# A change to a kernel

A Trainium2 kernel in Tile for eight cores. Each change is traced through the code before it is run; then its result is given, and at the end why.

## The inputs

From the reference program:

~~~python
kernel_name = 'mk_adaln_d1_jaxref_r4_fb3e24'
~~~

The reference program's inputs, by name, type and shape, before any split over the cores:

~~~text
L0_attn_x: bfloat16 [1, 2048, 512]
L0_attn_Wqkv_w: bfloat16 [1536, 512]
L0_attn_Wqkv_b: bfloat16 [1536]
L0_ffn_gate_w: bfloat16 [32, 512]
L0_ffn_Wg: bfloat16 [32, 512, 192]
L0_ffn_Wu: bfloat16 [32, 512, 192]
L0_ffn_Wd: bfloat16 [32, 192, 512]
L0_ffn_cWg: bfloat16 [16, 512, 128]
L0_ffn_cWu: bfloat16 [16, 512, 128]
L0_ffn_cWd: bfloat16 [16, 128, 512]
L0_c: bfloat16 [1, 512]
L0_wmod: bfloat16 [512, 3072]
~~~

## The kernel

This version passes the check below. Parts that the changes do not touch are left out, as marked.

~~~python
import numpy as np
# ... lines 2 to 8 stand in the diff
AF = mybir.ActivationFunctionType
ALU = mybir.AluOpType
AX = mybir.AxisListType
PSUM = bass.MemoryType.PSUM
GROUPS = [list(range(8))]
T = 2048
NT = 16
HD = 32
# ... lines 17 to 23 stand in the diff
def _tables():
    inv = 1.0 / 10000.0 ** (np.arange(0, 32, 2, dtype=np.float32) / 32)
    fr = np.outer(inv, np.arange(T, dtype=np.float32))
    cos, sin = np.cos(fr), np.sin(fr)
    c = np.concatenate([cos] * 8, 0).astype(np.float16)
    s = np.concatenate([-sin, sin] * 4, 0).astype(np.float16)
    return np.stack([c, s], 1)
def _bconst():
    bf = ml_dtypes.bfloat16
    ident = np.eye(128)
# ... lines 34 to 36 left out
    iota = np.tile(np.arange(1, CAP + 1), (128, 1))
    return np.concatenate([ident, tri, ones, causal, iota], 1).astype(bf)
def _hconst():
    ident = np.eye(128)
# ... lines 41 to 44 left out
    return np.concatenate([ident, perm], 1).astype(np.float16)
def kernel(tc, ins, outs):
# ... lines 47 to 50 left out
    gate_d = ins["L0_ffn_gate_w"]
    Wg_d, Wu_d, Wd_d = ins["L0_ffn_Wg"], ins["L0_ffn_Wu"], ins["L0_ffn_Wd"]
    cWg_d, cWu_d, cWd_d = ins["L0_ffn_cWg"], ins["L0_ffn_cWu"], ins["L0_ffn_cWd"]
    c_d, wmod_d = ins["L0_c"], ins["L0_wmod"]
    out_d = outs[0]
    cs_t = nc.inline_tensor(_tables(), name="k_cs")
    bc_t = nc.inline_tensor(_bconst(), name="k_bc")
    hc_t = nc.inline_tensor(_hconst(), name="k_hc")
    wmr = wmod_d.rearrange("(j p) m -> p j m", p=128)
# ... lines 60 to 66 stand in the diff
        iota = bc[:, 512:512 + CAP]
        identh, perm = hc[:, 0:128], hc[:, 128:256]
        xo = cp.tile([128, 2, 512], BF, name="xo")
        OT = cp.tile([64, T], HF, name="OT")
        recv = [cp.tile([64, 8, 128], HF, name=f"recv{t}") for t in range(2)]
        x1 = [cp.tile([128, 512], F32, name=f"x1_{t}") for t in range(2)]
        hb = [cp.tile([128, 512], HF, name=f"hb{t}") for t in range(2)]
        posm = [cp.tile([128, 32], BF, name=f"posm{t}") for t in range(2)]
        mk = [cp.tile([128, 32], BF, name=f"mk{t}") for t in range(2)]
        cw = [cp.tile([128, 32], F32, name=f"cw{t}") for t in range(2)]
        gbr = cp.tile([128, 512], F32, name="gbr")
        cbr = cp.tile([128, 512], HF, name="cbr")
        sbr = cp.tile([128, 512], HF, name="sbr")
        gat = cp.tile([128, 64], F32, name="gat")
        GA = cp.tile([64, 8, 2, 32], HF, name="GA")
# ... lines 82 to 109 stand in the diff
        aw = pa_cm.__enter__()
        if True:
            a1_cm = tc.tile_pool(name="att1", bufs=1)
            ap = a1_cm.__enter__()
            c_sb = ap.tile([128, 4], BF, name="c_sb")
            wq = ap.tile([128, 2, 512], BF, name="wq", tag="wq")
            bq = ap.tile([128, 2], BF, name="bq")
            cs0 = ap.tile([128, 2, 512], HF, name="cs0")
            cs1 = ap.tile([128, 2, 1536], HF, name="cs1")
            wga = ap.tile([128, 4, 64], BF, name="wga")
            gw = ap.tile([32, 512], BF, name="gw")
            KZ = aw.tile([128, T], HF, name="KZ", bufs=1)
            QZ = [aw.tile([128, T], HF, name=f"QZ{h}", bufs=1) for h in range(2)]
            VA = aw.tile([128, NT, 2, 33], BF, name="VA", bufs=1)
# ... lines 124 to 126 left out
            for z in (KZ, QZ[0], QZ[1]):
                nc.vector.memset(z[:], 0.0)
            nc.scalar.dma_start(out=c_sb[:], in_=c_d[0, :].rearrange("(j p) -> p j", p=128))
            nc.scalar.dma_start(out=hc[:], in_=hc_t[:, :])
            xr = x_d[0].rearrange("(t q) e -> q t e", t=2)
            for t in range(2):
                nc.sync.dma_start(out=xo[:, t, :], in_=xr[bass.ds(pid * 128, 128), t, :])
            wm_s = [ap.tile([128, 4, 512], BF, name=f"wm{m}", tag=f"wm{m}") for m in range(2)]
# ... lines 135 to 145 stand in the diff
                nc.gpsimd.dma_start(out=bq[64 * k:64 * k + 64, 0:1], in_=br[k, bass.ds(pidp * 64, 64), :])
            nc.gpsimd.dma_start(out=bq[0:64, 1:2], in_=br[2, bass.ds(pidp * 64, 64), :])
            nc.sync.dma_start(out=wga[:], in_=wmr[:, :, bass.ds(pid * 64 + 1024, 64)])
# ... lines 149 to 157 stand in the diff
            nc.vector.tensor_scalar(ex[:], ex[:], 1.0, None, ALU.add)
            nc.vector.reciprocal(ex[:], ex[:])
            nc.vector.tensor_tensor(sc[:], cf[:], ex[:], ALU.mult)
# ... lines 161 to 167 stand in the diff
            mv = [ap.tile([128, 2], F32, name=f"mv{t}") for t in range(2)]
            rstd = [ap.tile([128, 1], F32, name=f"rstd{t}") for t in range(2)]
            for t in range(2):
                nc.vector.bn_stats(st[t][:], xo[:, t, :])
                nc.vector.bn_aggr(mv[t][:], st[t][:])
                nc.vector.tensor_scalar(rstd[t][:], mv[t][:, 1:2], EPS, None, ALU.add)
                nc.gpsimd.tensor_tensor(rstd[t][:], rstd[t][:], negh[:, 0:1], ALU.pow)
            for t in range(2):
                xn = ap.tile([128, 512], HF, name="xn", tag="q1", bufs=2)
                nc.vector.tensor_scalar(xn[:], xo[:, t, :], mv[t][:, 0:1], rstd[t][:, 0:1], ALU.subtract, ALU.mult)
                pt = ps.tile([128, 4, 128], HF, name="pt", tag="pp", bufs=3)
                for j in range(4):
                    nc.tensor.transpose(pt[:, j, :], xn[:, j * 128:(j + 1) * 128], identh)
                if t == 0:
# ... lines 182 to 187 stand in the diff
            for j in range(8):
                nc.tensor.matmul(pmx[:], scrow[:, j, :], wmx[:, j % 4, :], start=(j == 0), stop=(j == 7))
            nc.vector.tensor_copy(mloc[:], pmx[:])
            with tc.collective(replica_groups=GROUPS, shared_outs=[xall[0][:], xall[1][:], mall[:]], sems=3) as cc:
                sems = cc.sems
                parts = [(xall[t][:].rearrange("p r j f -> p r (j f)"), xm[t][:].rearrange("p j f -> p (j f)")) for t in range(2)]
                parts.append((mall[:], mloc[:]))
                incs = [cc.remote_dma_broadcast_einops(o_, i_, remote_sem=sems[k], repeat="R p f -> S p R f")
                        for k, (o_, i_) in enumerate(parts)]
                for k, dst in enumerate((xall[0], xall[1], mall)):
                    cc.wait_inc(sems[k], incs[k], acquire=[dst[:]])
            wT = ap.tile([128, 4, 192], BF, name="wT")
            pt = ps.tile([128, 4, 256], BF, name="ptw", tag="pp", bufs=3)
            for j in range(4):
                nc.tensor.transpose(pt[:, j, 0:128], wq[:, 0, j * 128:(j + 1) * 128], ident)
                nc.tensor.transpose(pt[:, j, 128:192], wq[0:64, 1, j * 128:(j + 1) * 128], ident[0:64, 0:64])
            nc.scalar.copy(wT[:], pt[:, :, 0:192])
            pm = ps.tile([128, 8], F32, name="pm", tag="pp", bufs=3)
            n = 0
            for m in range(8):
                for j in range(4):
                    nc.tensor.matmul(pm[:, m:m + 1], wm_s[m // 4][:, j, (m % 4) * 128:(m % 4) * 128 + 128], scb[:, 0, j:j + 1],
                                     start=(n == 0), stop=(j == 3), skip_group_check=True)
                    n += 1
            sa = ap.tile([128, 4], HF, name="sa")
            ca1 = ap.tile([128, 4], F32, name="ca1")
            nc.vector.tensor_copy(sa[:], pm[:, 0:4])
            nc.vector.tensor_scalar(ca1[:], pm[:, 4:8], 1.0, None, ALU.add)
            ws = ap.tile([128, 4, 192], HF, name="ws")
            for j in range(4):
                nc.vector.tensor_scalar(ws[:, j, :], wT[:, j, :], ca1[:, j:j + 1], None, ALU.mult)
            pb = ps.tile([128, 2], F32, name="pb", tag="pp", bufs=3)
            for j in range(4):
                nc.tensor.matmul(pb[:, 0:1], wT[:, j, 0:128], sa[:, j:j + 1], start=(j == 0), stop=(j == 3), skip_group_check=True)
            for j in range(4):
                nc.tensor.matmul(pb[0:64, 1:2], wT[:, j, 128:192], sa[:, j:j + 1], start=False, stop=(j == 3), skip_group_check=True)
            bqk = ap.tile([128, 1], F32, name="bqk")
# ... lines 225 to 233 stand in the diff
                tab = cs0 if ch == 0 else cs1
                ts = slice(0, 512) if ch == 0 else slice(512 * ch - 512, 512 * ch)
                v = {}
                def pa_():
                    p1 = ps.tile([128, 512], F32, name="p1", tag="pp", bufs=3)
                    for j in range(4):
                        nc.tensor.matmul(p1[:], ws[:, j, 0:128], xall[t][:, r0:r0 + 4, j, :], start=(j == 0), stop=(j == 3))
                    v["q1"] = q1 = ap.tile([128, 512], HF, name="q1", tag="q1", bufs=2)
                    if ch == 0:
                        nc.scalar.activation(q1[:], p1[:], AF.Identity, bias=bqk[:, 0:1])
                    else:
                        nc.vector.tensor_scalar(q1[:], p1[:], bqk[:, 0:1], None, ALU.add)
                def pb_():
                    q1 = v["q1"]
                    p2 = ps.tile([128, 512], F32, name="p2", tag="pp", bufs=3)
                    nc.tensor.matmul(p2[:], perm, q1[:], start=True, stop=True)
                    t1 = ap.tile([128, 512], HF, name="t1", tag="t1", bufs=2)
                    t2 = ap.tile([128, 512], HF, name="t2", tag="t2", bufs=2)
                    nc.vector.tensor_tensor(t1[:], q1[:], tab[:, 0, ts], ALU.mult)
                    nc.vector.tensor_tensor(t2[:], p2[:], tab[:, 1, ts], ALU.mult)
                    nc.vector.tensor_tensor(KZ[0:64, sl], t1[64:128, :], t2[64:128, :], ALU.add)
                    for h in range(2):
                        hs = slice(32 * h, 32 * h + 32)
                        nc.vector.tensor_tensor(QZ[h][hs, sl], t1[hs, :], t2[hs, :], ALU.add)
                def pc_(half):
                    if half == 0:
                        v["pv"] = ps.tile([128, 4, 64], F32, name="pv", tag="pp", bufs=3)
                    pv = v["pv"]
                    for i in (2 * half, 2 * half + 1):
                        for j in range(4):
                            nc.tensor.matmul(pv[:, i, :], xall[t][:, r0 + i, j, :], ws[:, j, 128:192],
                                             start=(i == 0 and j == 0), stop=(j == 3), skip_group_check=True)
                    if half == 1:
                        cp_ = nc.scalar.copy if ch == 0 else nc.vector.tensor_copy
                        cp_(VA[:, 4 * ch:4 * ch + 4, :, 0:32], pv[:].rearrange("p i (h d) -> p i h d", h=2))
# ... lines 269 to 271 left out
            def score(c, kt):
                lo = max(0, kt - 4 * c)
                n0 = lo * 128
                S = ps.tile([128, 2, 512], F32, name="S", tag="S", bufs=2)
                diag = kt >= 4 * c
                for h in range(2):
                    nc.tensor.matmul(S[:, h, n0:512], KZ[:, kt * 128:(kt + 1) * 128],
                                     QZ[h][:, 512 * c + n0:512 * c + 512], start=True, stop=not diag, skip_group_check=True)
                if diag:
                    for h in range(2):
                        nc.tensor.matmul(S[:, h, n0:n0 + 128], ident, causal, start=False, stop=True, skip_group_check=True)
                Pt = aw.tile([128, 2, 512], BF, name="Pt", tag="Pt", bufs=5)
                nc.scalar.activation(Pt[:, :, n0:512], S[:, :, n0:512], AF.Exp, scale=SCALE)
                pend.append((c, kt, Pt, lo))
            def av():
                c, kt, Pt, lo = pend.pop(0)
                if kt == 0:
                    Os[c] = ps.tile([128, 4, 2, 33], F32, name="O", tag="O", bufs=1)
                O = Os[c]
                for qt in range(lo, 4):
                    for h in range(2):
                        nc.tensor.matmul(O[:, qt, h, :], Pt[:, h, qt * 128:(qt + 1) * 128], VA[:, kt, h, :],
                                         start=(kt == 0 and qt == 0 and h == 0), stop=(kt == 4 * c + qt), skip_group_check=True)
                if kt == 4 * c + 3:
                    finish(c)
            def finish(c):
                O = Os[c]
                rc = aw.tile([128, 4, 2], F32, name="rc", tag="rc")
                nc.vector.reciprocal(rc[:], O[:, :, :, 32])
                On = aw.tile([128, 4, 2, 32], HF, name="On", tag="On")
                nc.vector.tensor_tensor(On[:], O[:, :, :, 0:32], rc[:].unsqueeze(3).to_broadcast([128, 4, 2, 32]), ALU.mult)
                po = ps.tile([64, 4, 128], HF, name="po", tag="pp", bufs=3)
                for qt in range(4):
                    nc.tensor.transpose(po[:, qt, :], On[:, qt, :, :].rearrange("p h d -> p (h d)"), identh)
                nc.vector.tensor_scalar(OT[:, 512 * c:512 * c + 512], po[:].rearrange("p a b -> p (a b)"),
                                        bv_c[:, 0:1], ga_c[:, 0:1], ALU.add, ALU.mult)
            def clamp(dst, src, np_, n):
                sgn = ap.tile([128, n], F32, name=f"sgn{n}", tag=f"sgn{n}", bufs=1)
                nc.vector.tensor_scalar(sgn[0:np_, :], src, 0.0, 2.0, ALU.is_ge, ALU.mult)
                nc.vector.tensor_scalar(sgn[0:np_, :], sgn[0:np_, :], -1.0, None, ALU.add)
                nc.vector.tensor_tensor(dst, src, sgn[0:np_, :], ALU.mult)
                nc.vector.scalar_tensor_tensor(dst, dst, 0.25, sgn[0:np_, :], ALU.max, ALU.mult)
            def mods_ga():
                pg = ps.tile([64, 1], F32, name="pga", tag="pp", bufs=3)
                for j in range(8):
                    nc.tensor.matmul(pg[:], wga[:, j % 4, :], scb[:, j // 4, j % 4:j % 4 + 1], start=(j == 0), stop=(j == 7))
                clamp(ga_c[:], pg[:], 64, 1)
            def load_late(poke):
# ... lines 320 to 326 stand in the diff
            onesf = ap.tile([32, 128], F32, name="onesf", tag="wq")
            gh = ap.tile([32, 2, 512], HF, name="gh", tag="wm1")
            red = ap.tile([32, 2], F32, name="red")
            dg = ap.tile([32, 64], F32, name="dg")
            def mods2cb():
                nc.gpsimd.memset(onesf[:], 1.0)
                nc.gpsimd.tensor_scalar(cbr[:], cb_r, 1.0, None, ALU.add)
                nc.gpsimd.tensor_copy(sbr[:], sb_r)
                nc.vector.scalar_tensor_tensor(gwp[:], cb_r[0:32, :], 1.0, gw[:], ALU.add, ALU.mult)
                nc.vector.tensor_copy(gh[:, 0, :], gwp[:])
                nc.vector.tensor_tensor(gh[:, 1, :], gwp[:], gh[:, 0, :], ALU.subtract)
                nc.vector.tensor_reduce(red[:, 0:1], gwp[:], AX.X, ALU.add)
            def mods2sb():
                gws = ap.tile([128, 512], F32, name="gws", tag="sgn512")
                nc.vector.tensor_tensor(gws[0:32, :], sb_r[0:32, :], gw[:], ALU.mult)
                nc.vector.tensor_reduce(red[:, 1:2], gws[0:32, :], AX.X, ALU.add)
            def mods2gb():
                clamp(gbr[:], gb_r, 128, 512)
            def mods2g():
                for k in range(2):
                    nc.vector.tensor_scalar(dg[:, 32 * k:32 * k + 32], bc[0:32, 0:32], red[:, k:k + 1], None, ALU.mult)
                pg = ps.tile([128, 64], F32, name="pgs", tag="pp", bufs=3)
                nc.tensor.matmul(pg[:], onesf[:], dg[:], start=True, stop=True)
                nc.vector.tensor_copy(gat[:], pg[:])
                pga = ps.tile([64, 8, 2, 32], HF, name="pgA", tag="pp", bufs=3)
                for s in range(8):
                    for k in range(2):
                        nc.tensor.transpose(pga[:, s, k, :], gh[:, k, 64 * s:64 * s + 64], identh[0:32, 0:32])
                nc.vector.tensor_copy(GA[:], pga[:])
                pgx = ps.tile([128, 4, 2, 32], HF, name="pgX", tag="pp", bufs=3)
                for j in range(4):
                    for k in range(2):
                        nc.tensor.transpose(pgx[:, j, k, :], gh[:, k, 128 * j:128 * j + 128], identh[0:32, 0:32])
                nc.vector.tensor_copy(GX[:], pgx[:])
            def mods2x(t):
                px = ps.tile([128, 4, 128], BF, name="px", tag="pp", bufs=3)
                for j in range(4):
                    nc.tensor.transpose(px[:, j, :], xo[:, t, 128 * j:128 * j + 128], ident)
                nc.vector.tensor_copy(xoT[:, t], px[:])
            rt = {}
            def route_pre(t):
                pl = ps.tile([128, 32], F32, name="pl", tag="pp", bufs=3)
                for n in range(8):
                    nc.tensor.matmul(pl[:], xoT[:, t, n // 2, :], GX[:, n // 2, n % 2, :], start=(n == 0), stop=False)
                rt[t] = pl
                rt[t, "pa"] = pa = ps.tile([128, 512], F32, name="pa", tag="pp", bufs=3)
                nc.tensor.matmul(pa[:], ident, xo[:, t, :], start=True, stop=False, skip_group_check=True)
            def route(t):
                pl = rt[t]
                pa = rt[t, "pa"]
                for s in range(8):
                    nc.tensor.matmul(pa[:, 64 * s:64 * s + 64], recv[t][:, s, :], identh[0:64, 0:64],
# ... lines 379 to 390 stand in the diff
                nc.vector.tensor_scalar(nmr[:], mv2[:, 0:1], rs[:, 0:1], -1.0, ALU.mult, ALU.mult)
                u = aw.tile([128, 32], F32, name="u", tag="u")
                lg = aw.tile([128, 32], F32, name="lg", tag="lg")
                nc.vector.scalar_tensor_tensor(u[:], gat[:, 0:32], nmr[:, 0:1], gat[:, 32:64], ALU.mult, ALU.add)
                nc.vector.scalar_tensor_tensor(lg[:], pl[:], rs[:, 0:1], u[:], ALU.mult, ALU.add)
                m8 = aw.tile([128, 8], F32, name="m8", tag="m8")
                nc.vector.max(m8[:], lg[:])
                nc.vector.tensor_scalar(mk[t][:], lg[:], m8[:, 3:4], None, ALU.is_ge)
# ... lines 399 to 401 left out
                nc.vector.tensor_scalar(nm[:], m8[:, 0:1], -1.0, None, ALU.mult)
                nc.scalar.activation(ee[:], lg[:], AF.Exp, bias=nm[:, 0:1])
                rt[t] = (ee, sm)
                pp = ps.tile([128, 32], F32, name="ppos", tag="pp", bufs=3)
                nc.tensor.matmul(pp[:], tri, mk[t][:], start=True, stop=(t == 0))
                if t == 1:
                    nc.tensor.matmul(pp[:], ones, mk[0][:], start=False, stop=True)
                xn2 = aw.tile([128, 512], HF, name="xn2", tag="xn2")
                if t == 0:
                    nc.gpsimd.tensor_scalar(xn2[:], x1[t][:], rs[:, 0:1], nmr[:, 0:1], ALU.mult, ALU.add)
                else:
                    nc.scalar.activation(xn2[:], x1[t][:], AF.Identity, scale=rs[:, 0:1], bias=nmr[:, 0:1])
                nc.vector.scalar_tensor_tensor(posm[t][:], pp[:], 1.0, mk[t][:], ALU.add, ALU.mult)
                onehot(0, t)
                nc.vector.tensor_tensor(xn2[:], xn2[:], cbr[:], ALU.mult)
                nc.vector.tensor_tensor(hb[t][:], xn2[:], sbr[:], ALU.add)
            def weights(t):
                ee, sm = rt[t]
                nc.vector.scalar_tensor_tensor(ee[:], ee[:], 1.0, mk[t][:], ALU.mult, ALU.mult, accum_out=sm[:])
                nc.vector.reciprocal(sm[:], sm[:])
                nc.vector.tensor_scalar(cw[t][:], ee[:], sm[:, 0:1], None, ALU.mult)
            def onehot(q, t):
                nc.vector.tensor_tensor(G[q][t][:], iota.unsqueeze(1).to_broadcast([128, 8, CAP]),
                                        posm[t][:, 8 * q:8 * q + 8].unsqueeze(2).to_broadcast([128, 8, CAP]), ALU.is_equal)
# ... lines 426 to 442 stand in the diff
                score(*steps[i])
                for f in hooks.get(i, []):
                    f()
                if len(pend) > LAG:
                    done = pend[0][0:2]
                    av()
                    if done == (1, 7):
# ... lines 450 to 519 stand in the diff
                for k in range(2):
# ... lines 521 to 615 stand in the diff
~~~

## The check

Each version is built for the chip and then run in the instruction-level simulator with its race detector on. The run must end, and the outputs must be finite and agree with the reference within bounds. A version can fail by a data race, a semaphore race, a deadlock, NaN or inf, wrong values, a read of memory that it has not written, or a refusal by the build. The simulator fills memory that was never written with NaN and refuses most reads of bytes that still belong to an earlier tile. Tile gives a tile its slot at its first write; tiles of one tag take their slots in the order in which the code first writes them, while other ready work may be reordered; a deadlock over slots is found when the kernel is built.

## Change 1, to the kernel above

~~~diff
--- before.py
+++ after.py
@@ -2,7 +2,9 @@
 import ml_dtypes
 import concourse.bass as bass
 from concourse import mybir
-from concourse.kernels.custom_comms.mesh import tile_mesh_allgather_device, tile_mesh_alltoall_device
+from concourse.kernels.custom_comms.mesh import tile_mesh_alltoall_device
+from concourse.libnrt import PhysicalAddress
+from concourse.replica_groups import CoreAddress, get_dma_mask_from_physical, logical_to_physical_core_id
 BF = mybir.dt.bfloat16
 HF = mybir.dt.float16
 F32 = mybir.dt.float32
@@ -17,7 +19,7 @@
 EPS = 1e-5
 CAP = 64
 NP = 16
-WB = 7
+NB = 11
 SCALE = float(1.0 / np.sqrt(32))
 def input_shard_spec():
     return {}
@@ -60,7 +62,7 @@
     pid = nc.sync.partition_id()
     pidp = nc.gpsimd.partition_id()
     with tc.tile_pool(name="consts", bufs=1) as cp, \
-            tc.tile_pool(name="wts", bufs=WB) as wp:
+            tc.tile_pool(name="wts", bufs=NB) as wp:
         bc = cp.tile([128, 4 * 128 + CAP], BF, name="bc")
         hc = cp.tile([128, 256], HF, name="hc")
         ident, tri, ones, causal = (bc[:, 128 * i:128 * i + 128] for i in range(4))
@@ -82,28 +84,32 @@
         GX = cp.tile([128, 4, 2, 32], HF, name="GX")
         xoT = cp.tile([128, 2, 4, 128], BF, name="xoT")
         negh = cp.tile([128, 2], F32, name="negh")
-        aL = [cp.tile([128, 2, 128], BF, name=f"aL{i}") for i in range(2)]
-        aR = [cp.tile([128, 128], BF, name=f"aR{i}") for i in range(2)]
         G = [[cp.tile([128, 8, CAP], BF, name=f"G{q}_{t}") for t in range(2)] for q in range(4)]
-        def load_pair(p, poke=None):
-            W = wp.tile([128, 6144], BF, name="W", tag="W")
+        def wslot(poke=None):
+            W = wp.tile([128, 4096], BF, name="W", tag="W")
             if poke is not None:
-                nc.gpsimd.tensor_copy(W[:, 0:6144:512], poke)
+                nc.gpsimd.tensor_copy(W[:, 0:4096:512], poke[:, 0:8])
+            return W
+        def load_up(p, poke=None):
+            W = wslot(poke)
             gu = W[:, 0:3072].rearrange("p (e k f) -> p e k f", e=2, k=2)
-            dm = W[:, 3072:4096].rearrange("p (e f) -> p e f", e=2)
-            dr = W[:, 4096:4608]
-            cgu = W[:, 4608:5632].rearrange("p (k f) -> p k f", k=2)
-            cd = W[:, 5632:6144]
+            cgu = W[:, 3072:4096].rearrange("p (k f) -> p k f", k=2)
             for k, s in ((0, Wg_d), (1, Wu_d)):
                 nc.sync.dma_start(out=gu[:, :, k, :], in_=s[2 * p:2 * p + 2].rearrange("e (p j) i -> p e (j i)", j=4))
             for k, s in ((0, cWg_d), (1, cWu_d)):
                 nc.sync.dma_start(out=cgu[:, k, :], in_=s[p].rearrange("(p j) i -> p (j i)", j=4))
-            nc.sync.dma_start(out=dm, in_=Wd_d[2 * p:2 * p + 2, 0:128, :].rearrange("e i h -> i e h"))
+            return dict(gu=gu.rearrange("p e k (j i) -> p e k j i", j=4), cgu=cgu.rearrange("p k (j i) -> p k j i", j=4))
+        def load_down(h, q):
+            W = wslot()
+            hs = slice(256 * h, 256 * h + 256)
+            dm = W[:, 0:2048].rearrange("p (e f) -> p e f", e=8)
+            dr = W[:, 2048:3072].rearrange("p (a f) -> p a f", a=4)
+            cd = W[:, 3072:4096].rearrange("p (a f) -> p a f", a=4)
+            nc.sync.dma_start(out=dm, in_=Wd_d[8 * q:8 * q + 8, 0:128, hs].rearrange("e i f -> i e f"))
             for k in range(2):
-                nc.sync.dma_start(out=dr[64 * k:64 * k + 64, :], in_=Wd_d[2 * p + k, 128:192, :])
-            nc.sync.dma_start(out=cd, in_=cWd_d[p])
-            return dict(gu=gu.rearrange("p e k (j i) -> p e k j i", j=4), dm=dm, dr=dr,
-                        cgu=cgu.rearrange("p k (j i) -> p k j i", j=4), cd=cd)
+                nc.sync.dma_start(out=dr[64 * k:64 * k + 64], in_=Wd_d[8 * q:8 * q + 8, 128:192, hs].rearrange("(a k) i f -> k i a f", k=2)[k])
+            nc.sync.dma_start(out=cd, in_=cWd_d[4 * q:4 * q + 4, :, hs].rearrange("a i f -> i a f"))
+            return dict(dm=dm, dr=dr, cd=cd)
         ps_cm = tc.tile_pool(name="ps", bufs=1, space=PSUM)
         ps = ps_cm.__enter__()
         pa_cm = tc.tile_pool(name="attp", bufs=2)
@@ -135,11 +141,11 @@
             wmx = ap.tile([128, 4, 192], BF, name="wmx")
             nc.scalar.dma_start(out=bc[:], in_=bc_t[:, :])
             nc.sync.dma_start(out=wm_s[0][:], in_=wmr[:, :, 0:512])
+            nc.sync.dma_start(out=wm_s[1][:], in_=wmr[:, :, 512:1024])
             wr = wqkv_d.rearrange("(t o) e -> t o e", t=3)
             for k in range(2):
                 nc.sync.dma_start(out=wq[64 * k:64 * k + 64, 0, :], in_=wr[k, bass.ds(pid * 64, 64), :])
             nc.sync.dma_start(out=wq[0:64, 1, :], in_=wr[2, bass.ds(pid * 64, 64), :])
-            nc.scalar.dma_start(out=wm_s[1][:], in_=wmr[:, :, 512:1024])
             nc.sync.dma_start(out=wmx[:], in_=wmr[:, :, bass.ds(pid * 192 + 1536, 192)])
             br = bqkv_d.rearrange("(t o u) -> t o u", t=3, u=1)
             for k in range(2):
@@ -149,9 +155,9 @@
             nc.sync.dma_start(out=cs0[:], in_=cs_t[:, :, 0:512])
             sc = ap.tile([128, 4], F32, name="sc")
             scb = ap.tile([128, 2, 4], BF, name="scb")
-            scl = ap.tile([128, 4], F32, name="scl")
-            scrow = ap.tile([128, 8, 128], BF, name="scrow")
-            cf = ap.tile([128, 4], F32, name="cf")
+            scl = ap.tile([128, 4], F32, name="scl", tag="cfx")
+            scrow = ap.tile([128, 8, 128], BF, name="scrow", tag="sgn512")
+            cf = ap.tile([128, 4], F32, name="cf", tag="cfx", bufs=1)
             ex = ap.tile([128, 4], F32, name="ex")
             nc.vector.tensor_copy(cf[:], c_sb[:])
             nc.scalar.activation(ex[:], cf[:], AF.Exp, scale=-1.0)
@@ -161,7 +167,6 @@
             nc.vector.tensor_copy(scb[:, 0, :], sc[:])
             nc.vector.tensor_tensor(scl[:], sc[:], scb[:, 0, :], ALU.subtract)
             nc.vector.tensor_copy(scb[:, 1, :], scl[:])
-            nc.gpsimd.tensor_copy(scrow[:], scb[:].rearrange("p a b -> p (a b)").unsqueeze(2).to_broadcast([128, 8, 128]))
             xm = [ap.tile([128, 4, 128], HF, name=f"xm{t}") for t in range(2)]
             xall = [ap.tile([128, 8, 4, 128], HF, name=f"xall{t}") for t in range(2)]
             st = [ap.tile([128, 6], F32, name=f"st{t}") for t in range(2)]
@@ -182,6 +187,7 @@
                     nc.scalar.copy(xm[t][:], pt[:])
                 else:
                     nc.vector.tensor_copy(xm[t][:], pt[:])
+            nc.gpsimd.tensor_copy(scrow[:], scb[:].rearrange("p a b -> p (a b)").unsqueeze(2).to_broadcast([128, 8, 128]))
             mall = ap.tile([128, 8, 192], F32, name="mall")
             mloc = ap.tile([128, 192], F32, name="mloc")
             pmx = ps.tile([128, 192], F32, name="pmx", tag="pp", bufs=3)
@@ -225,9 +231,6 @@
             nc.vector.tensor_tensor(bqk[:], pb[:, 0:1], bq[:, 0:1], ALU.add)
             nc.vector.tensor_tensor(bv_c[:], pb[0:64, 1:2], bq[0:64, 1:2], ALU.add)
             nc.gpsimd.memset(VA[:, :, :, 32:33], 1.0)
-            for i in range(2):
-                nc.gpsimd.memset(aL[i][:], 0.0)
-                nc.gpsimd.memset(aR[i][:], 0.0)
             def qkv_pieces(ch):
                 t, r0 = ch // 2, 4 * (ch % 2)
                 sl = slice(512 * ch, 512 * ch + 512)
@@ -320,7 +323,9 @@
                 nc.gpsimd.tensor_copy(cs1[:, 0, 0:12], poke)
                 nc.sync.dma_start(out=cs1[:, :, 0:512], in_=cs_t[:, :, 512:1024])
                 nc.sync.dma_start(out=cs1[:, :, 512:1536], in_=cs_t[:, :, 1024:2048])
-                nc.sync.dma_start(out=gw[:], in_=gate_d[:, :])
+            def load_gate():
+                nc.gpsimd.tensor_copy(gw[:, 0:32], VA[0:32, 7, 0, 0:32])
+                nc.gpsimd.dma_start(out=gw[:], in_=gate_d[:, :])
             mflat = mall[:].rearrange("p r f -> p (r f)")
             sb_r, cb_r, gb_r = mflat[:, 0:512], mflat[:, 512:1024], mflat[:, 1024:1536]
             gwp = ap.tile([32, 512], F32, name="gwp", tag="wm0")
@@ -379,12 +384,12 @@
                                      start=False, stop=(s == 7), skip_group_check=True)
                 for n in range(16):
                     nc.tensor.matmul(pl[:], recv[t][:, n // 2, :], GA[:, n // 2, n % 2, :], start=False, stop=(n == 15))
-                nc.scalar.copy(x1[t][:], pa[:])
                 st2 = aw.tile([128, 6], F32, name="st2", tag="st2")
                 mv2 = aw.tile([128, 2], F32, name="mv2", tag="mv2")
                 rs = aw.tile([128, 1], F32, name="rs", tag="rs")
                 nmr = aw.tile([128, 1], F32, name="nmr", tag="nmr")
                 nc.vector.bn_stats(st2[:], pa[:])
+                nc.scalar.copy(x1[t][:], pa[:])
                 nc.vector.bn_aggr(mv2[:], st2[:])
                 nc.vector.tensor_scalar(rs[:], mv2[:, 1:2], EPS, None, ALU.add)
                 nc.gpsimd.tensor_tensor(rs[:], rs[:], negh[:, 0:1], ALU.pow)
@@ -426,17 +431,14 @@
             mods_ga()
             poke = xall[1][:, 7, 0, 0:12]
             load_late(poke)
-            pairs = {}
-            for p in range(WB):
-                pairs[p] = load_pair(p, poke)
+            ups = {p: load_up(p, poke) for p in range(NB)}
             def a2a(t):
                 tile_mesh_alltoall_device(tc, recv[t][:], OT[:, 1024 * t:1024 * t + 1024].rearrange("p (s f) -> p s f", s=8), replica_groups=GROUPS)
             q1_, q2_, q3_ = qkv_pieces(1), qkv_pieces(2), qkv_pieces(3)
             hooks = {0: q1_[0:2], 1: q1_[2:4],
-                     5: q2_[0:1], 6: q2_[1:2], 7: q2_[2:3], 8: q2_[3:4],
-                     11: [mods2cb], 12: [mods2sb],
-                     13: q3_[0:1], 14: q3_[1:2], 15: q3_[2:3], 16: q3_[3:4],
-                     17: [mods2gb], 18: [mods2g], 19: [lambda: mods2x(0)], 20: [lambda: mods2x(1)]}
+                     4: [load_gate], 5: q2_[0:1], 6: q2_[1:2], 7: q2_[2:3], 8: q2_[3:4],
+                     11: q3_[0:1], 12: q3_[1:2], 13: q3_[2:3], 14: q3_[3:4],
+                     15: [mods2cb, mods2sb], 16: [mods2gb], 17: [mods2g], 18: [lambda: mods2x(0)], 19: [lambda: mods2x(1)]}
             steps = [(c, kt) for c in range(4) for kt in range(4 * c + 4)]
             LAG = 2
             def step(i):
@@ -450,70 +452,94 @@
                         a2a(0)
             for f in qkv_pieces(0):
                 f()
-            for i in range(24):
+            for i in range(20):
                 step(i)
             a1_cm.__exit__(None, None, None)
             mp_cm = tc.tile_pool(name="moew", bufs=2, reuse_waits="tile")
             mw = mp_cm.__enter__()
             G2 = {}
             st_ = {}
+            xg = [mw.tile([128, 4, 512], HF, name=f"xg{q}", bufs=1) for q in range(4)]
+            PT = [mw.tile([128, 4, 2, 128], BF, name=f"PT{q}", bufs=1) for q in range(4)]
+            aL = mw.tile([128, NP, 2, 128], BF, name="aL", bufs=1)
+            aR = mw.tile([128, NP, 128], BF, name="aR", bufs=1)
+            aS = mw.tile([128, NP, 128], BF, name="aS", bufs=1)
             def g2(q, t):
-                if t == 0:
-                    G2[q] = mw.tile([128, 2, 8, CAP], BF, name="G2", tag="G2")
-                nc.gpsimd.tensor_tensor(G2[q][:, t], G[q][t][:], cw[t][:, 8 * q:8 * q + 8].unsqueeze(2).to_broadcast([128, 8, CAP]), ALU.mult)
+                G2[q, t] = g = mw.tile([128, 8, CAP], BF, name="G2", tag="G2", bufs=3)
+                nc.gpsimd.tensor_tensor(g[:], G[q][t][:], cw[t][:, 8 * q:8 * q + 8].unsqueeze(2).to_broadcast([128, 8, CAP]), ALU.mult)
             def prep(p):
-                w = pairs[p]
+                w = ups[p]
                 wrem = mw.tile([128, 2, 4, 2, 64], BF, name="wrem", tag="wrem", bufs=3)
                 for k in range(2):
                     nc.gpsimd.tensor_copy(wrem[:, :, :, k, :], w["gu"][:, :, k, :, 128:192])
-                st_[p] = dict(wrem=wrem)
+                st_[p] = wrem
+            def hview(t, j):
+                return hb[t][:].rearrange("p (c j) -> p j c", j=4)[:, j, :]
+            def gview(q, t):
+                return G[q][t][:].rearrange("p e s -> p (e s)")
+            def gather0(q, j):
+                pg = ps.tile([128, 512], F32, name="pg0", tag="pp", bufs=3)
+                nc.tensor.matmul(pg[:], hview(0, j), gview(q, 0), start=True, stop=True)
+                nc.vector.tensor_copy(xg[q][:, j, :], pg[:])
+            def trans(q, t, pool, tag, **kw):
+                tp = pool.tile([128, 4, 128], BF, name="tp", tag=tag, **kw)
+                for i in range(4):
+                    nc.tensor.transpose(tp[:, i, :], G2[q, t][:, 2 * i:2 * i + 2, :].rearrange("p e s -> p (e s)"), ident)
+                nc.vector.tensor_copy(PT[q][:, :, t, :], tp[:])
             def r0():
                 route_pre(0)
                 route(0)
                 weights(0)
-                for q in range(1, 4):
+                nc.gpsimd.memset(aL[:], 0.0)
+                nc.gpsimd.memset(aR[:], 0.0)
+            def r1(q):
+                if q:
                     onehot(q, 0)
-                g2(0, 0)
-                g2(1, 0)
-                for p in range(3):
-                    prep(p)
-            hooks = {28: [r0], 36: [lambda: route_pre(1)]}
-            for i in range(24, 40):
+                g2(q, 0)
+            hooks = {20: [r0], 36: [lambda: route_pre(1)]}
+            for q in range(4):
+                hooks.setdefault(23 + q, []).append(lambda q=q: r1(q))
+                hooks.setdefault(25 + 2 * q, []).append(lambda q=q: trans(q, 0, ps, "pp", bufs=3))
+                if q:
+                    for j in range(4):
+                        hooks.setdefault(24 + 4 * (q - 1) + j, []).append(lambda q=q, j=j: gather0(q, j))
+            hooks.setdefault(34, []).append(lambda: [prep(p) for p in range(3)])
+            for i in range(20, 40):
                 step(i)
             while pend:
                 av()
             a2a(1)
+            junk = mw.tile([128, 512], HF, name="junk", bufs=1)
+            nc.gpsimd.memset(junk[:], 0.0)
             route(1)
+            nc.vector.tensor_copy(junk[0:64, 0:1], recv[1][:, 0, 0:1])
+            pj = ps.tile([128, 512], F32, name="pj", tag="O", bufs=1)
+            for _ in range(7):
+                nc.tensor.matmul(pj[:], identh, junk[:], start=True, stop=True)
             dummy = aw.tile([128, 1], F32, name="dummy", bufs=1)
             nc.scalar.activation(dummy[:], rt[1][0][:, 0:1], AF.Silu)
             ps_cm.__exit__(None, None, None)
-        with tc.tile_pool(name="moe", bufs=1, reuse_waits="tile") as mp, \
-                tc.tile_pool(name="ps2", bufs=1, space=PSUM, reuse_waits="tile") as ps2:
-            acc = [ps2.tile([128, 512], F32, name=f"acc{t}", offset=2048 * t) for t in range(2)]
-            PT = {}
-            xgs = {}
-            def gather_j(q, j):
-                if j == 0:
-                    xgs[q] = mw.tile([128, 4, 512], HF, name="xg", tag="xg")
-                pg = ps2.tile([128, 512], F32, name="pgat", tag="pg", bufs=1, offset=2048 * 2)
-                for t in range(2):
-                    nc.tensor.matmul(pg[:], hb[t][:].rearrange("p (c j) -> p j c", j=4)[:, j, :],
-                                     G[q][t][:].rearrange("p e s -> p (e s)"), start=(t == 0), stop=(t == 1))
+        with tc.tile_pool(name="ps2", bufs=1, space=PSUM, reuse_waits="tile") as ps2:
+            acc = [ps2.tile([128, 2, 256], F32, name=f"acc{h}", offset=2048 * (2 if h == 0 else 7)) for h in range(2)]
+            def ybank(shape, dt, name):
+                return ps2.tile(shape, dt, name=name, tag="Y", bufs=2, offset=0)
+            pg0 = [ps2.tile([128, 512], F32, name="pgat0", tag="R" if j % 2 else "U", bufs=2, offset=2048 * (5 if j % 2 else 3)) for j in range(4)]
+            for t in range(2):
+                for j in range(4):
+                    nc.tensor.matmul(pg0[j][:], hview(t, j), gview(0, t), start=(t == 0), stop=(t == 1))
+            for j in range(4):
                 if j % 2 == 0:
-                    nc.vector.tensor_copy(xgs[q][:, j, :], pg[:])
+                    nc.vector.tensor_copy(xg[0][:, j, :], pg0[j][:])
                 else:
-                    nc.scalar.copy(xgs[q][:, j, :], pg[:])
-            def gather_p(q):
-                tp = ps2.tile([128, 4, 2, 128], BF, name="tp", tag="pg", bufs=1, offset=2048 * 2)
-                for i in range(4):
-                    for t in range(2):
-                        nc.tensor.transpose(tp[:, i, t, :], G2[q][:, t, 2 * i:2 * i + 2, :].rearrange("p e s -> p (e s)"), ident)
-                PT[q] = mw.tile([128, 4, 2, 128], BF, name="PT", tag="PT")
-                nc.vector.tensor_copy(PT[q][:], tp[:])
+                    nc.scalar.copy(xg[0][:, j, :], pg0[j][:])
+            def gather1(q, j):
+                pg = ybank([128, 512], F32, "pg1")
+                nc.tensor.matmul(pg[:], hview(1, j), gview(q, 1), start=True, stop=True)
+                nc.vector.tensor_tensor(xg[q][:, j, :], pg[:], xg[q][:, j, :], ALU.add)
             def up(p):
-                w, xg = pairs[p], xgs[p // 4]
+                w, x = ups[p], xg[p // 4]
                 q0 = (p % 4) * 128
-                gu, cgu, wrem = w["gu"], w["cgu"], st_[p]["wrem"]
+                gu, cgu, wrem = w["gu"], w["cgu"], st_[p]
                 U = ps2.tile([128, 4, 128], F32, name="U", tag="U", bufs=2, offset=2048 * 3)
                 R = ps2.tile([128, 128], F32, name="R", tag="R", bufs=2, offset=2048 * 5)
                 first = True
@@ -521,95 +547,105 @@
                     for e in range(2):
                         for j in range(4):
                             nc.tensor.matmul(U[:, k, 64 * e:64 * e + 64], gu[:, e, k, j, 0:128],
-                                             xg[:, j, q0 + 64 * e:q0 + 64 * e + 64],
+                                             x[:, j, q0 + 64 * e:q0 + 64 * e + 64],
                                              start=first, stop=(j == 3), skip_group_check=True)
                             first = False
                     for j in range(4):
-                        nc.tensor.matmul(U[:, 2 + k, :], cgu[:, k, j, :], xg[:, j, q0:q0 + 128],
+                        nc.tensor.matmul(U[:, 2 + k, :], cgu[:, k, j, :], x[:, j, q0:q0 + 128],
                                          start=False, stop=(j == 3), skip_group_check=True)
                 for e in range(2):
                     for j in range(4):
                         nc.tensor.matmul(R[:, 64 * e:64 * e + 64], wrem[:, e, j, :, :].rearrange("p k i -> p (k i)"),
-                                         xg[:, j, q0 + 64 * e:q0 + 64 * e + 64],
+                                         x[:, j, q0 + 64 * e:q0 + 64 * e + 64],
                                          start=(e == 0 and j == 0), stop=(j == 3), skip_group_check=True)
                 sg = mw.tile([128, 2, 128], BF, name="sg", tag="sg")
                 nc.scalar.activation(sg[:], U[:, 0:4:2, :], AF.Silu)
                 sr = mw.tile([64, 128], BF, name="sr", tag="sr")
                 nc.scalar.activation(sr[:], R[0:64, :], AF.Silu)
-                al, ar = aL[p % 2], aR[p % 2]
                 for e in range(2):
-                    nc.vector.tensor_tensor(al[:, e, 64 * e:64 * e + 64], sg[:, 0, 64 * e:64 * e + 64],
-                                            U[:, 1, 64 * e:64 * e + 64], ALU.mult)
-                    nc.vector.tensor_tensor(ar[64 * e:64 * e + 64, 64 * e:64 * e + 64], sr[:, 64 * e:64 * e + 64],
-                                            R[64:128, 64 * e:64 * e + 64], ALU.mult)
-                asm = mw.tile([128, 128], BF, name="asm", tag="asm")
-                nc.vector.scalar_tensor_tensor(asm[:], sg[:, 1, :], 0.05, U[:, 3, :], ALU.mult, ALU.mult)
-                st_[p]["asm"] = asm
-            def down(p):
-                w = pairs[p]
-                al, ar, asm = aL[p % 2], aR[p % 2], st_[p]["asm"]
-                Y = ps2.tile([128, 512], F32, name="Y", tag="Y", bufs=1, offset=2048 * 7)
-                nc.tensor.matmul(Y[:], al[:, 0, :], w["dm"][:, 0, :], start=True, stop=False)
-                nc.tensor.matmul(Y[:], al[:, 1, :], w["dm"][:, 1, :], start=False, stop=False)
-                nc.tensor.matmul(Y[:], asm[:], w["cd"], start=False, stop=False)
-                nc.tensor.matmul(Y[:], ar[:], w["dr"], start=False, stop=True)
-                y = mw.tile([128, 512], BF, name="y", tag="y")
-                nc.vector.tensor_tensor(y[:], Y[:], gbr[:], ALU.mult)
-                st_[p]["y"] = y
-            def combine(p):
-                for t in range(2):
-                    nc.tensor.matmul(acc[t][:], PT[p // 4][:, p % 4, t, :], st_[p]["y"][:], start=(p == 0), stop=(p == NP - 1))
-            xgs[0] = mw.tile([128, 4, 512], HF, name="xg", tag="xg")
-            pg0 = [ps2.tile([128, 512], F32, name="pgat0", tag="R" if j % 2 else "U", bufs=2, offset=2048 * (5 if j % 2 else 3)) for j in range(4)]
-            for t in range(2):
-                for j in range(4):
-                    nc.tensor.matmul(pg0[j][:], hb[t][:].rearrange("p (c j) -> p j c", j=4)[:, j, :],
-                                     G[0][t][:].rearrange("p e s -> p (e s)"), start=(t == 0), stop=(t == 1))
-            for j in range(4):
-                if j % 2 == 0:
-                    nc.vector.tensor_copy(xgs[0][:, j, :], pg0[j][:])
-                else:
-                    nc.scalar.copy(xgs[0][:, j, :], pg0[j][:])
+                    es = slice(64 * e, 64 * e + 64)
+                    nc.vector.tensor_tensor(aL[:, p, e, es], sg[:, 0, es], U[:, 1, es], ALU.mult)
+                    nc.vector.tensor_tensor(aR[es, p, es], sr[:, es], R[64:128, es], ALU.mult)
+                nc.vector.scalar_tensor_tensor(aS[:, p, :], sg[:, 1, :], 0.05, U[:, 3, :], ALU.mult, ALU.mult)
             weights(1)
-            g2(0, 1)
             for q in range(1, 4):
                 onehot(q, 1)
-            g2(1, 1)
-            for p in range(NP + 2):
-                if p < NP:
-                    if 3 <= p + 1 < NP:
-                        prep(p + 1)
-                    q = p // 4 + 1
-                    if q < 4:
-                        if p % 4 == 1 and q > 1:
-                            g2(q, 0)
-                            g2(q, 1)
-                        if p % 4 == 2:
-                            gather_j(q, 0)
-                            gather_j(q, 1)
-                        if p % 4 == 3:
-                            gather_j(q, 2)
-                            gather_j(q, 3)
-                    up(p)
-                    if p == 0:
-                        gather_p(0)
-                if 0 <= p - 1 < NP:
-                    down(p - 1)
-                    if p - 1 + WB < NP:
-                        pairs[p - 1 + WB] = load_pair(p - 1 + WB)
-                if 0 <= p - 2 < NP:
-                    combine(p - 2)
-                if p < NP and p % 4 == 3 and p // 4 + 1 < 4:
-                    gather_p(p // 4 + 1)
-            mine = mp.tile([128, 2, 512], BF, name="mine")
-            every = mp.tile([128, 8, 2, 512], BF, name="every")
-            for t in range(2):
-                nc.vector.tensor_tensor(mine[:, t, :], acc[t][:], x1[t][:], ALU.add)
-            tile_mesh_allgather_device(tc, every[:].rearrange("p r t f -> p r (t f)"), mine[:].rearrange("p t f -> p (t f)"),
-                                       "R p f -> S p R f", replica_groups=GROUPS)
-            orr = out_d[0].rearrange("(t r p) e -> p r t e", p=128, t=2)
-            for t in range(2):
-                for k in range(2):
-                    nc.sync.dma_start(out=orr[:, 4 * k:4 * k + 4, t], in_=every[:, 4 * k:4 * k + 4, t])
+            downs = {}
+            queue = [("u", p) for p in range(NP)] + [("d", h, q) for h in range(2) for q in range(4)]
+            def load_next(i):
+                if i < len(queue):
+                    if queue[i][0] == "u":
+                        ups[queue[i][1]] = load_up(queue[i][1])
+                    else:
+                        downs[queue[i][1:]] = load_down(*queue[i][1:])
+            for p in range(NP):
+                if 3 <= p + 1 < NP:
+                    prep(p + 1)
+                q = p // 4 + 1
+                if p % 4 == 0:
+                    g2(p // 4, 1)
+                up(p)
+                load_next(p + NB)
+                if q < 4:
+                    if p % 4 == 1:
+                        gather1(q, 0)
+                        gather1(q, 1)
+                    if p % 4 == 2:
+                        gather1(q, 2)
+                        gather1(q, 3)
+                if p % 4 == 2:
+                    trans(p // 4, 1, ps2, "Y", bufs=2, offset=0)
+            ev = []
+            mine = [[mw.tile([128, 256], BF, name=f"mine{h}{t}", bufs=1) for t in range(2)] for h in range(2)]
+            pend2 = []
+            def combine():
+                h, p, y, i = pend2.pop(0)
+                for t in range(2):
+                    nc.tensor.matmul(acc[h][:, t, :], PT[p // 4][:, p % 4, t, :], y[:, i, :],
+                                     start=(p == 0 and t == 0), stop=(p == NP - 1), skip_group_check=True)
+            for h in range(2):
+                for p0 in range(0, NP, 2):
+                    w = downs[h, p0 // 4]
+                    Y = ybank([128, 2, 256], F32, "Y")
+                    for i in range(2):
+                        p, a = p0 + i, (p0 + i) % 4
+                        for n, (lhs, rhs) in enumerate(((aL[:, p, 0, :], w["dm"][:, 2 * a, :]), (aL[:, p, 1, :], w["dm"][:, 2 * a + 1, :]),
+                                                        (aS[:, p, :], w["cd"][:, a, :]), (aR[:, p, :], w["dr"][:, a, :]))):
+                            nc.tensor.matmul(Y[:, i, :], lhs, rhs, start=(i == 0 and n == 0), stop=(n == 3), skip_group_check=True)
+                    y = mw.tile([128, 2, 256], BF, name="y", tag="y")
+                    nc.vector.tensor_tensor(y[:], Y[:], gbr[:, 256 * h:256 * h + 256].unsqueeze(1).to_broadcast([128, 2, 256]), ALU.mult)
+                    while len(pend2) > 0:
+                        combine()
+                    pend2 += [(h, p0, y, 0), (h, p0 + 1, y, 1)]
+                while pend2:
+                    combine()
+                for t in range(2):
+                    nc.vector.tensor_tensor(mine[h][t][:], acc[h][:, t, :], x1[t][:, 256 * h:256 * h + 256], ALU.add)
+            for h in range(2):
+                W = wslot()
+                nc.gpsimd.memset(W[:], 0.0)
+                ev.append(W)
+            evv = [W[:].rearrange("p (t r f) -> p t r f", t=2, r=8) for W in ev]
+            with tc.collective(replica_groups=GROUPS, shared_outs=[W[:] for W in ev], sems=4) as cc:
+                sems = cc.sems
+                for arm in tc.SwitchCoreId([mybir.EngineType.Pool], n=128):
+                    rank = arm.logical % 8
+                    root = logical_to_physical_core_id(arm.logical - rank, arm.node_id_4)
+                    dst = CoreAddress.from_physical(root)
+                    mask = get_dma_mask_from_physical(int(arm) % 128, root)
+                    for h in range(2):
+                        for t in range(2):
+                            cc.remote_dma(evv[h][:, t, rank, :], mine[h][t][:], remote_sem=sems[2 * h + t],
+                                          pid=dst.pnc, routing_id=dst.rid, dma_engine_mask=mask)
+                    if rank == 0:
+                        total = sum(bin(get_dma_mask_from_physical(logical_to_physical_core_id(arm.logical + r, arm.node_id_4), root)).count("1")
+                                    for r in range(8))
+                        for h in range(2):
+                            for t in range(2):
+                                cc.wait_inc(sems[2 * h + t], total, acquire=[evv[h][:, t]])
+            orr = out_d[0].rearrange("(t r p) e -> t p r e", p=128, t=2)
+            for h in range(2):
+                for t in range(2):
+                    nc.sync.dma_start(out=orr[t][:, :, 256 * h:256 * h + 256], in_=evv[h][:, t])
         mp_cm.__exit__(None, None, None)
         pa_cm.__exit__(None, None, None)
~~~

### Trace

1. Hunks in order.
 - Imports: the allgather helper goes; address helpers come in.
 - `WB = 7` slots of 12288 B become `NB = 11` slots of 8192 B in tag "W".
 - `load_pair` splits into `load_up` and `load_down`; `aL`, `aR` leave `consts`.
 - The `wm_s[1]` load moves to the sync queue. `scl`/`cf` share tag "cfx", and `scrow` joins tag "sgn512" and is written later.
 - The gate load becomes `load_gate`, hook 4. `bn_stats` precedes the `x1` copy.
 - Hooks shift; `att1` closes after step 19 instead of 23.
 - `moew` gains `aL`, `aR`, `aS` and `junk`, holds `xg` and `PT` as four one-slot tiles each, and gives G2 3 bufs. The t=0 gathers of quarters 1 to 3 and the t=0 transposes run in tag "pp".
 - `ps2` is rearranged: Y in banks 0-1, acc in 2 and 7, U in 3-4, R in 5-6.
 - The down phase runs after all ups, per output half h.
 - The allgather becomes remote sends to rank 0, into two zeroed W tiles.

2. Does SBUF fit? Bytes per partition, each padded to 32.
 - `consts`: 1152+512+2048+4096+4096+4096+2048+128+128+256+2048+1024+1024+256+1024+512+2048+32+8192 = 34720. With `ga_c` and `bv_c` of `aw` (allocated out of sight) at 64 the running sum is 34784.
 - `wts`: 11×8192 = 90112.
 - `attp`: 14400 for KZ, QZ, VA; Pt 10240; On 1024; xn2 2048; rc and the small tiles, with guessed sizes for the hidden `ee`, `sm`, `nm`, about 1312. That is about 29024.
 - `att1`: c_sb 32, wq 2048, bq 32, cs0 2048, cs1 6144, wga 512, gw 1024, wm 8192, wmx 1536, sc/scb/cfx/ex 128, sgn512 2048, xm 2048, xall 16384, st/mv/rstd 192, q1 2048, mall 6144, mloc 768, wT 1536, sa/ca1 64, ws 1536, bqk 32, t1+t2 4096, sgn1/red 64, dg 256: 58912.
 - The sum is 212832, against 208 KiB = 212992, the usable size that the Trainium skill's SBUF page gives as approximate. It fits, with only the small hidden tiles estimated.
 - `moew` replaces `att1`: 16384+8192+8192+4096+4096+3072+6144+1024+1024+512+2048+2048 = 56832, which is smaller than 58912.

3. Do the shared tags lose data? `cf` is written first, read by the Exp and by `sc[:] = cf*ex`; only afterwards does `scl` get its first write. `scrow` is read by the eight `pmx` matmuls, long before `gws` (hook 15) and `sgn` (hook 16). The order of first writes matches the order of need.

4. Is `scrow` written before its read? The Pool copy now stands after the t-loop and before `for j in range(8): ... scrow[:, j, :]`. It is.

5. `wslot(poke)`: `W[:, 0:4096:512]` has 8 columns and `poke[:, 0:8]` has 8. `load_up` fills 3072+1024 columns. `load_down` fills 2048+1024+1024 and leaves no hole. In `dr`, "(a k) i f -> k i a f"[k] is [64,4,256], expert 8q+2a+k in partitions 64k. With p = 4q+a this is expert 2p+k, the one that `aR[es, p, es]` carries.

6. `load_gate` at hook 4 reads `VA[0:32, 7, 0, 0:32]`. Chunk 1 writes VA tiles 4..7 in hook 1 (`q1_[2:4]`). The bytes exist, and the DMA into `gw` follows the Pool copy as a write over the same tile. `gw` is first used at hook 15.

7. Are the hooks early enough? Chunk 2 starts at step 12 and q2 ends at hook 8; chunk 3 starts at step 24 and q3 ends at hook 14. (1,7) is step 11 and is popped at step 13, so `a2a(0)` precedes r0 at 20. GX, GA, gat come at 17, xoT at 18-19, cbr/sbr at 15. No printed `ap` user runs after step 19: `clamp` last runs at 16 and `finish` uses `aw`.

8. Can slots deadlock?
 - G2 (3): written at 23, 24, 25; the fourth at hook 26 needs `trans(0,0)`, which hook 25 holds. Later, `g2(q,1)` at p%4==0 meets `trans` at p%4==2.
 - "pp" (3): `route_pre(1)` holds two from 36. The last gather is at 35 and the last t=0 transpose at 31; after that only `po` and `ppos` take the third, one after the other.
 - wrem (3): `prep(3)` precedes `up(2)` but needs only `up(0)` finished.
 - W (11): `load_next(p+11)` stands after `up(p)`. p=0 brings tile 11, p=5 the first down, p=12 tile 23, the last. Final tiles 24 and 25 take the slots of ups 13 and 14.
 - y (2): the write of n+2 needs combine of n, which stands in iteration n+1. No cycle.

9. Hook 24 holds `r1(1)` before `gather0(1,0)`, because the loop appends r1 first. `G[1][0]` is therefore written before its read. For q=2 and q=3 the onehot comes at 25 and 26, and the gathers at 28 and 32.

10. Are gathered values right? `gather1` adds `pg` to `xg[q][:, j, :]` in place, one PSUM operand and one SBUF operand. A slot holds a token of one t only, since `posm[1]` counts on from `ones`·`mk[0]`, so one addend is zero. `gather1(q)` at p = 4q-3 and 4q-2 precedes `up(4q)`. Quarter 0 sums both t in `pg0` in PSUM.

11. PSUM accumulation. Y: `start=(i == 0 and n == 0)` clears the bank; i=1 then finds clear bits and overwrites, in disjoint columns. That is the Trainium skill's PSUM rule for two groups in one bank. `acc[h]`: start only at p=0, t=0; t=1 occupies the other 256 columns and no later start clears it. First trip p=0, middle p=8 with `PT[2][:, 0]`, last p=15 with `PT[3][:, 3]`. Banks 0-1, 2, 3-4, 5-6, 7 are disjoint, and `tp` and `pg1` rotate in tag "Y" under Tile's tracking.

12. `aL`, `aR` are zeroed whole on Pool in r0, and each p writes its diagonal blocks; the lhs reads cover zeros and blocks. `aS[:, p, :]` is written in full. `junk` is zeroed before `pj` reads it; `pj` has no consumer and fits the bank of tag "O".

13. The send. evv is t2×r8×f256 = 4096 columns. Each rank sends [128,256] to `evv[h][:, t, rank, :]` on `sems[2*h+t]`, so each semaphore has one wait, for the sum of all eight masks. Could a remote write meet the root's memset? Both W are `shared_outs`, so the collective is ordered after the memset as their earlier writer, before peers are told ready. The helper's internals are not printed, and the Trainium skill does not say how many increments a mask gives.

14. Do the other cores read unwritten bytes? `wslot` is zeroed by `nc.gpsimd.memset(W[:], 0.0)` on every core, so ranks 1..7 store finite zeros. Only rank 0 stores the result. Whether ranks 1..7 are compared is not printed; if they are, wrong values follow. The output map "(t r p) e -> t p r e" matches the token split by t and pid.

15. Weighing: no certain fault was found. The riskiest new access is the remote write into reused W slots, closed by `shared_outs=[W[:] for W in ev]` together with the root's `acquire=[evv[h][:, t]]`. The remaining doubts are a comparison on non-root cores and the SBUF margin. The forecast is a pass.

Verdict before the run: it passes the check (chance of passing: 75 in 100).

### Result

The version passed the check.

## Why change 1 passed

A near version read memory that it had not written, or went out of bounds:

~~~text
concourse.bass_interp.WorkerFailure: Worker process crashed during simulation: 5 (exit code 1), 7 (exit code 1)
Worker 5 raised RuntimeError: Attempt to read data for sbuf tensor W_2543 (id: 282) accessed memory that's potentially conflicting with
- W_1585 (line 89, id: 210)
(The other workers' errors are in this exception's `raised`, and on stderr.)
~~~

From that version to this one:

~~~diff
--- before.py
+++ after.py
@@ -624,4 +624,5 @@
             for h in range(2):
                 W = wslot()
+                nc.gpsimd.memset(W[:], 0.0)
                 ev.append(W)
             evv = [W[:].rearrange("p (t r f) -> p t r f", t=2, r=8) for W in ev]
~~~

The place that could break is the final store on cores other than the root. Every core runs `nc.sync.dma_start(out=orr[t][:, :, 256 * h:256 * h + 256], in_=evv[h][:, t])`, but all sends go to `root`, and `cc.wait_inc` stands under `if rank == 0:`. On ranks 1 to 7 no transfer ever fills the two W tiles, which reuse weight slots (of ups 13 and 14 by the count of `NB = 11`).

The line that keeps this right is `nc.gpsimd.memset(W[:], 0.0)`, executed on every core ahead of the collective. It makes each new W the owner of its bytes, so ranks 1 to 7 store zeros. The root's parts arrive over those zeros, and its reads wait for the announced counts through `acquire=[evv[h][:, t]]`.

The near version differs only by that line. Workers 5 and 7 crashed, and the one error printed, worker 5's, is a read of `W_2543` that was "potentially conflicting with" `W_1585`: bytes still belonging to an earlier W tile. The message does not name the instruction, but the store is the only printed one that reads these two tiles. The deciding rule, that most reads of bytes still belonging to an earlier tile are refused, comes from the stated check and this message. Passing shows that the zeros on the other cores do no harm to the check. Neither version was run on a chip.

The trace in hindsight. The forecast was right. Step 14 decided it: it asked whether the other cores read unwritten bytes and closed on the memset, which the near run confirms. Step 15 then ranks the remote write as the riskiest access; the near run shows the local read on non-root cores is where the protection is needed. The space sums in step 2 recount to 212832 and 56832.

Step 2 guesses the hidden small tiles; steps 6 and 7 rest on the left-out list that `qkv_pieces` returns; step 13 leaves the mask counts to unseen code. The result settles step 14's doubt about comparing ranks 1 to 7, and the one about the SBUF margin.

To carry over. When an allgather becomes sends to one root, but every core still stores the receive buffer, check which local instruction writes that buffer on the cores that receive nothing, above all when it reuses a slot.
